# A change to a kernel

A Trainium2 kernel in raw Bass. Each change is traced through the code before it is run; then its result is given, and at the end why.

## The inputs

From the reference program:

~~~python
kernel_name = 'mk_lm_tower_d1_tok_ids512_r4_4ccd8a'
~~~

The reference program's inputs, by name, type and shape:

~~~text
x: int32 [8, 1024]
L0_tok_emb_2: float32 [25000, 128]
L0_tok_emb_3: float32 [25000, 128]
L0_tok_emb_4: float32 [25000, 128]
L0_tok_proj_w: float32 [128, 384]
L0_tok_proj_b: float32 [128]
L0_attn_w_k: float32 [128, 128]
L0_attn_w_v: float32 [128, 128]
L0_attn_w_q: float32 [128, 128]
L0_attn_W0: float32 [128, 256]
L0_attn_W1: float32 [256, 128]
L0_ffn_Wr: float32 [128, 8]
L0_ffn_br: float32 [8]
L0_ffn_W1: float32 [8, 128, 512]
L0_ffn_W2: float32 [8, 128, 512]
L0_ffn_W3: float32 [8, 512, 128]
~~~

## The kernel

This version passes the check below. Parts that the changes do not touch are left out, as marked.

~~~python
import math
from contextlib import ExitStack
import concourse.bass as bass
from concourse import mybir
P = 128
BATCH, SEQ = 8, 1024
TOK = BATCH * SEQ
D = 128
H = 256
F = 512
E = 8
NGRAM = 3
VOCAB = 25000
CHUNK = 64
NCHUNK = SEQ // CHUNK
NT = TOK // P
GT = 4
GTOK = GT * P
NG = TOK // GTOK
GPS = SEQ // GTOK
NS = NT + E - 1
ROW = 132
RSTD, NMR, SCORE = 128, 129, 130
RING = 8
WPARTS = 8
WCOLS = 2 * E * F // WPARTS
PART = 16
LAG = 6
ALPHA, LR, DECAY = 0.1, 0.01, 0.9
EPS = 1e-5
TINY = 2.0 ** -60
GRAD = -LR * 2.0 / (BATCH * CHUNK * D)
MAGIC = float(0x5F3759DF)
SKIP = float(1 << 20)
BIG = 3.0e38
def wait(eng, sem, value):
    if isinstance(value, int) and value <= 0:
        return
    eng.wait_ge(sem, value)
def tower(nc, x, emb2, emb3, emb4, proj_w, proj_b, w_k, w_v, w_q, W0, W1, Wr, br, F1, F2, F3, out):
    f32, bf16, i32 = mybir.dt.float32, mybir.dt.bfloat16, mybir.dt.int32
    f32r = mybir.dt.float32r
    ALU, ACT, AX = mybir.AluOpType, mybir.ActivationFunctionType, mybir.AxisListType.X
    tables = [emb2, emb3, emb4]
    ctx = ExitStack()
    with ctx:
        def sb(name, shape, dt=f32):
            return ctx.enter_context(nc.sbuf_tensor(name, shape, dt))
        def sem(name):
            return ctx.enter_context(nc.semaphore(name))
        colf = sb("colf", [P, P])
        colb = sb("colb", [P, P], bf16)
        rowf = sb("rowf", [P, 1])
        ident = sb("ident", [P, P])
        before = sb("before", [P, P], bf16)
# ... lines 56 to 77 left out
        with nc.sbuf_tensor("xnF_all", [P, TOK], f32) as xnF_all, nc.sbuf_tensor("up_w", [P, 2 * E * F], f32) as up_w:
# ... lines 79 to 81 left out
        f3_s = sb("f3_s", [P, E, 4, D])
# ... lines 83 to 86 left out
        work = sb("work", [P, 16384])
        at = [0]
        def carve(cols, dt=f32):
            a = at[0]
            at[0] += cols
            assert at[0] <= 16384, at[0]
            v = work[:, a:a + cols]
            return v if dt is f32 else v.bitcast(dt)
        gath = [carve(NGRAM * GTOK).rearrange("p (n t d) -> p n t d", n=NGRAM, t=GT) for _ in range(2)]
        embF = [carve(NGRAM * GTOK).rearrange("p (n c) -> p n c", n=NGRAM) for _ in range(2)]
        xnT = [carve(GTOK).rearrange("p (t d) -> p t d", t=GT) for _ in range(2)]
        xnF = [carve(GTOK) for _ in range(2)]
        act_t = carve(GT * H)
        act_f = carve(2 * GTOK)
        zsq, rz2, ez = (carve(GT * H) for _ in range(3))
        lnz = rz2
        num = carve(GT * H)
        dz = carve(GT * H)
        res_t = carve(GTOK)
        res_f = sb("res_f", [P, GTOK])
        idx_all = sb("idx_all", [P, NGRAM, NT], i32)
        idx_g = [sb(f"idx_g{k}", [P, NGRAM, GT], i32) for k in range(2)]
        stats, mv = sb("stats", [P, GT, 6]), sb("mv", [P, 2 * GT, 2])
        ve, seed, ya, yb, rstd = (sb(n, [P, 2 * GT]) for n in ("ve", "seed", "ya", "yb", "rstd"))
        nmr = sb("nmr", [P, 2 * GT])
        at[0] = 0
        x2t = [carve(GTOK).rearrange("p (t d) -> p t d", t=GT) for _ in range(2)]
        x2f = [carve(GTOK) for _ in range(2)]
        route_at = at[0]
        act2 = [carve(2 * GTOK) for _ in range(2)]
        at[0] = route_at
        fE = NT * E
        big3 = lambda v: v.rearrange("p (j e) -> p j e", e=E)
        oh_a_at = at[0]
        eqm, cand, lg2 = big3(carve(fE)), big3(carve(fE)), big3(carve(fE))
        oh01 = carve(fE, bf16).rearrange("p (j v e) -> p j v e", v=2, e=E)
        ohm = big3(carve(fE // 2, bf16))
        incl, base = big3(carve(fE)), big3(carve(fE))
        m1, m2, imax, ex, den, s0, s1, pos = (carve(NT) for _ in range(8))
        t01 = carve(2 * NT).rearrange("p (j v) -> p j v", v=2)
        slot_a, slot_b, tile_b = (carve(NT // 2, bf16) for _ in range(3))
        pos_i, a_i, b_i = (carve(NT, i32) for _ in range(3))
        ones_f = carve(NT)
        cnt_a, cnt_b, full, kk = (carve(2 * E) for _ in range(4))
        cnt = carve(E, bf16)
        drop, stay, both, cx, sc = carve(2), carve(2), carve(2), carve(1), carve(2)
        nt_f, nt_i, nt_c, first = carve(E), carve(E, i32), carve(E), carve(E)
        starts = carve(NS * E).rearrange("p (a e) -> p a e", e=E)
        tile_e = carve(NS)
        NSP = NS + 1
        oh_b = carve(NT * P // 2, bf16).rearrange("p (j b) -> p j b", b=P)
        val_a = carve(NT * NSP, bf16).rearrange("p (j v a) -> p j v a", v=2, a=NSP)
        oh_a = work[:, oh_a_at:oh_a_at + NT * NSP // 2].bitcast(bf16).rearrange("p (j a) -> p j a", a=NSP)
        assert NT * NSP // 2 <= 5 * fE
        slot_v = sb("slot_v", [P, NSP])
        val0 = sb("val0", [P, NSP])
        slot_idx = sb("slot_idx", [P, NSP, 2], i32)
        slot_if = slot_idx[:].rearrange("p a v -> p (a v)")
        exp_idx = sb("exp_idx", [P, NSP], i32)
        at[0] = 0
        got = [sb(f"got{k}", [P, ROW]) for k in range(RING)]
        idx_s = [sb(f"idx_s{k}", [P, 2], i32) for k in range(RING)]
        xg = [carve(P) for _ in range(2)]
        xg_h, xg_l = ([sb(f"xg_{w}{k}", [P, P], f32r) for k in range(2)] for w in "hl")
        u1s = [carve(F) for _ in range(2)]
        hid = [carve(F) for _ in range(2)]
        act_e = [carve(F) for _ in range(2)]
        act_eF = [carve(F) for _ in range(2)]
        outs = [carve(P) for _ in range(2)]
        HW = P + 3
        at[0] = 0
        xw = carve(HW, i32)[0:NT]
        hb, h2, h3, h4, vv, rr, tt = (carve(HW)[0:NT] for _ in range(7))
        qi = carve(HW, i32)[0:NT]
        pz = ctx.enter_context(nc.psum_tensor("pz", [P, 1024], f32))
        pa = ctx.enter_context(nc.psum_tensor("pa", [P, 1024], f32))
        pe_ = [ctx.enter_context(nc.psum_tensor(f"pe{k}", [P, 512], f32)) for k in range(2)]
        ph = ctx.enter_context(nc.psum_tensor("ph", [P, 512], f32))
        pg = ctx.enter_context(nc.psum_tensor("pg", [P, 512], f32))
        rows_d = nc.dram_tensor("rows_d", (TOK, ROW), f32).ap()
        s_x, s_w, s_f, s_row = sem("x_loaded"), sem("weights_loaded"), sem("experts_loaded"), sem("rows_stored")
        s_const, s_pool0, s_hz = sem("constants_made"), sem("iotas_made"), sem("x_zeroed")
        s_hstep, s_hash = sem("hash_step"), sem("hashes_made")
        s_hT, s_idx = sem("hashes_transposed"), sem("indices_made")
        s_wT, s_wTs, s_wkz, s_wkzs = sem("weights_transposed"), sem("weight_copies"), sem("wkz_in_psum"), sem("wkz_made")
        s_icopy = [sem(f"group_indices{k}") for k in range(2)]
        s_gath = [[sem(f"gathered{k}_{n}") for n in range(NGRAM)] for k in range(2)]
        s_eT = [sem(f"embedding_transposed{n}") for n in range(NGRAM)]
        s_eF = [sem(f"embedding_copied{n}") for n in range(NGRAM)]
        s_h0, s_h0s = sem("h0_in_psum"), sem("h0_copied")
        s_bn, s_ag, s_nw, s_xn = sem("stats_made"), sem("stats_joined"), sem("newton_step"), sem("normed")
        s_xT, s_xF, s_xall = sem("normed_transposed"), sem("normed_copied"), [sem(f"normed_kept{k}") for k in range(2)]
# ... lines 179 to 182 left out
        s_da, s_dz, s_g0 = sem("da_in_psum"), sem("dz_made"), sem("grad0_added")
        s_gz = sem("gradients_zeroed")
        s_up, s_ups = sem("update_in_psum"), sem("update_copied")
        s_q, s_a2, s_h1, s_h1s = sem("zq_in_psum"), sem("gelu2_made"), sem("h1_in_psum"), sem("h1_copied")
        s_pair = sem("pair_scales_made")
        s_bn2, s_ag2, s_nw2, s_xn2 = sem("stats2_made"), sem("stats2_joined"), sem("newton2_step"), sem("normed2")
        s_x2T, s_x2F, s_lg, s_lgs = (sem(n) for n in ("normed2_transposed", "normed2_copied", "logits_in_psum", "logits_copied"))
        s_rt, s_cready, s_top, s_rtact, s_cnt, s_rank, s_ohm, s_rows = (sem(n) for n in (
            "route_step", "choices_summed", "top_two_found", "score_exp", "choices_counted", "ranks_in_psum", "choice_ready", "rows_ready"))
        s_onehot, s_slots, s_table = sem("one_hots_made"), sem("slots_in_psum"), sem("slot_table_made")
        s_is = sem("slot_indices_copied")
        s_got = [sem(f"rows_gathered{k}") for k in range(RING)]
        s_put = [sem(f"rows_scattered{k}") for k in range(2)]
        s_wh, s_wl = sem("expert_weights_high"), sem("expert_weights_low")
        s_xgH = sem("expert_in_high")
        s_xg, s_xgT, s_xgF = sem("expert_in_normed"), sem("expert_in_transposed"), sem("expert_in_copied")
        s_u, s_u1, s_hid, s_ea, s_eaT, s_eaF = (sem(n) for n in ("up_in_psum", "up1_copied", "hidden_made", "expert_gelu", "expert_gelu_transposed", "expert_gelu_copied"))
        s_y, s_o = sem("expert_out_in_psum"), sem("expert_out_made")
        def alone(eng, sem, value):
            if not isinstance(value, int):
                value = eng.to_reg(value)
            eng.wait_ge(s_const, 1)
            eng.wait_ge(sem, value)
        NSTEP = 12
        block = ctx.enter_context(nc.Block())
        def in_pairs(eng, body, lag=0):
            for i in range(1 + lag):
                body(i, i == 0, False)
            with eng.Fori(1 + lag, NG // 2 - 1) as i:
                body(i, False, False)
            body(NG // 2 - 1, False, True)
        def in_rings(eng, body):
            n = (NS + RING - 1) // RING
            body(0, True, False)
            with eng.Fori(1, n - 1) as i:
                body(i, False, False)
            body(n - 1, False, True)
        @block.sync
        def _(sp):
            xt = x.rearrange("b (j p) -> (b j) p", p=P)
            sp.wait_ge(s_hz, 1)
            sp.dma_start(xw[:, 2:2 + P], xt).then_inc(s_x, 16)
            sp.dma_start(xw[1:NT, 0:2], xt[0:NT - 1, P - 2:P]).then_inc(s_x, 16)
            sp.dma_start(xw[0:NT - 1, 2 + P:3 + P], xt[1:NT, 0:1], allow_slow_non_contiguous=True).then_inc(s_x, 16)
            for dst, src in ((proj_s[:], proj_w), (wk_s[:], w_k), (wv_s[:], w_v), (wq_s[:], w_q), (w0_s[:], W0),
                             (w1_s[:], W1.rearrange("(c p) d -> p c d", p=P)), (wr_s[:], Wr),
                             (bias_bc[:], proj_b[None, :].to_broadcast([P, D])),
                             (br_bc[:], br[None, :].to_broadcast([P, E]))):
                sp.dma_start(dst, src).then_inc(s_w, 16)
            sp.dma_start(up_w[:, E * F:2 * E * F].rearrange("p (e f) -> p e f", e=E), F1.rearrange("e p f -> p e f")).then_inc(s_f, 16)
            sp.dma_start(up_w[:, 0:E * F].rearrange("p (e f) -> p e f", e=E), F2.rearrange("e p f -> p e f")).then_inc(s_f, 16)
            sp.dma_start(f3_s[:], F3.rearrange("e (c p) d -> p e c d", p=P)).then_inc(s_f, 16)
            def keep(i, first, last):
                for par in range(2):
                    g = 2 * i + par
                    sp.wait_ge(s_xF, g + 1)
                    sp.dma_start(xnF_all[:, bass.ds(g * GTOK, GTOK)], xnF[par]).then_inc(s_xall[par], 16)
            in_pairs(sp, keep)
            sp.wait_ge(s_rows, 1)
            sp.dma_start(rows_d.rearrange("(j p) c -> p j c", p=P), rows[:]).then_inc(s_row, 16)
        @block.gpsimd
        def _(pool):
            nc.gpsimd.memset(xw[:], 0).then_inc(s_hz, 1)
            nc.gpsimd.iota(colf[:], pattern=[[1, P]], base=0, channel_multiplier=0,
                           allow_small_or_imprecise_dtypes=True).then_inc(s_pool0, 1)
            nc.gpsimd.iota(rowf[:], pattern=[[0, 1]], base=0, channel_multiplier=1,
                           allow_small_or_imprecise_dtypes=True).then_inc(s_pool0, 1)
            pool.wait_ge(s_idx, 1)
            def gathers(i, first, last):
                for par in range(2):
                    g = 2 * i + par
                    for n in range(NGRAM):
                        wait(pool, s_eT[n], g - 1)
                    nc.gpsimd.tensor_copy(idx_g[par][:], idx_all[:, :, bass.ds(g * GT, GT)]).then_inc(s_icopy[par], 1)
                    alone(pool, s_icopy[par], i + 1)
                    for n in range(NGRAM):
                        for t in range(GT):
                            nc.gpsimd.indirect_dma_start(
                                out=gath[par][:, n, t, :], out_offset=None, in_=tables[n],
                                in_offset=bass.IndirectOffsetOnAxis(ap=idx_g[par][:, n, t:t + 1], axis=0),
                            ).then_inc(s_gath[par][n], 16)
            in_pairs(pool, gathers)
            for c in range(WPARTS):
                C = slice(c * WCOLS, (c + 1) * WCOLS)
                pool.wait_ge(s_wh, c + 1)
                nc.gpsimd.tensor_tensor(up_l[:, C], up_w[:, C], up_h[:, C].bitcast(f32), ALU.subtract).then_inc(s_wl, 1)
            pool.wait_ge(s_table, 1)
            pool.wait_ge(s_row, 16)
            def gather(a, k, i):
                if not (isinstance(a, int) and a < RING):
                    pool.wait_ge(s_put[k % 2], 16 * ((a - RING) // 2 + 1) if isinstance(a, int)
                                 else 16 * (i * (RING // 2) + (k - RING) // 2 + 1))
                nc.gpsimd.tensor_copy(idx_s[k][:], slot_if[:, bass.ds(2 * a, 2)]).then_inc(s_is, 1)
                alone(pool, s_is, a + 1)
                nc.gpsimd.indirect_dma_start(
                    out=got[k][:], out_offset=None, in_=rows_d,
                    in_offset=bass.IndirectOffsetOnAxis(ap=idx_s[k][:, 0:1], axis=0)).then_inc(s_got[k], 16)
            def scatter(a, k):
                alone(pool, s_o, a + 1)
                nc.gpsimd.indirect_dma_start(
                    out=out.rearrange("b s d -> (b s) d"), in_=outs[k % 2],
                    out_offset=bass.IndirectOffsetOnAxis(ap=idx_s[k][:, 1:2], axis=0), in_offset=None,
                    bounds_check=TOK - 1, oob_is_err=False).then_inc(s_put[k % 2], 16)
            def move(i, first, last):
                for k in range(RING):
                    a = RING * i + k
                    if not (last and a >= NS):
                        gather(a, k, i)
                    if not (first and k < LAG):
                        scatter(a - LAG, (k - LAG) % RING)
            in_rings(pool, move)
            n = (NS + RING - 1) // RING
            for a in range(n * RING - LAG, NS):
                scatter(a, a % RING)
            for par in range(2):
                pool.wait_ge(s_put[par], 16 * ((NS - par + 1) // 2))
        @block.scalar
        def _(act):
            act.wait_ge(s_w, 16 * 9)
            nc.scalar.mul(nwv[:], wv_s[:], -1.0).then_inc(s_wTs, 1)
            act.wait_ge(s_wT, 1)
            nc.scalar.copy(projT[:], pz[:, 0:NGRAM * D].rearrange("p (n d) -> p n d", n=NGRAM)).then_inc(s_wTs, 1)
            nc.scalar.copy(wkT[:], pa[:, 0:D]).then_inc(s_wTs, 1)
            nc.scalar.copy(wqT[:], pa[:, D:2 * D]).then_inc(s_wTs, 1)
            nc.scalar.copy(w1T[:], pa[:, 2 * D:2 * D + H]).then_inc(s_wTs, 1)
            act.wait_ge(s_wkz, 1)
            nc.scalar.copy(wkz[:], ph[:, 0:H]).then_inc(s_wkzs, 1)
            def emb_copy(g, par, n):
                lo = (0 if par else 1 if n < 2 else 2)
                hi = GTOK - (1 if par and n > 0 else 0)
                act.wait_ge(s_eT[n], g + 1)
                wait(act, s_h0, g - 1)
                nc.scalar.copy(embF[par][:, n, lo:hi], pe_[(NGRAM * par + n) % 2][:, lo:hi]).then_inc(s_eF[n], 1)
            def normed_copy(g, par, i):
                act.wait_ge(s_xT, g + 1)
                wait(act, s_m, 2 * (g - 1))
                wait(act, s_xall[par], 16 * i)
                nc.scalar.copy(xnF[par], ph[:]).then_inc(s_xF, 1)
            act.wait_ge(s_const, 1)
            emb_copy(0, 0, 0)
            emb_copy(0, 0, 2)
            normed_copy(0, 0, 0)
            def slot(g, par, i, is_first, has1, has2):
# ... lines 326 to 333 left out
                wait(act, s_m, 2 * g)
                nc.scalar.copy(act_f, pa[:]).then_inc(s_aF, 1)
                if has2:
                    emb_copy(g + 2, par, 0)
# ... lines 338 to 348 left out
                nc.scalar.activation(ez, zsq, ACT.Exp, scale=-0.5).then_inc(s_e, 1)
            def memory(i, first, last):
                slot(2 * i, 0, i, first, True, not last)
                slot(2 * i + 1, 1, i, False, not last, not last)
            in_pairs(act, memory)
            pq = [pz, pa]
            def queries_gelu(g, par):
                act.wait_ge(s_q, g + 1)
                wait(act, s_h1, g - 1)
                nc.scalar.activation(act2[par], pq[par][:], ACT.Gelu).then_inc(s_a2, 1)
            def norm2(g, par, pairs):
                alone(act, s_pair, pairs)
                wait(act, s_x2T, g - 1)
                for t in range(GT):
                    c = par * GT + t
                    ins = nc.scalar.activation(x2t[par][:, t, :], rowsf[:, bass.ds((g * GT + t) * ROW, D)],
                                               ACT.Identity, bias=nmr[:, c:c + 1], scale=rstd[:, c:c + 1])
                ins.then_inc(s_xn2, 1)
            def x2_copy(g, par):
                act.wait_ge(s_x2T, g + 1)
                wait(act, s_lg, g - 1)
                nc.scalar.copy(x2f[par], pe_[par][:]).then_inc(s_x2F, 1)
            queries_gelu(0, 0)
            def recall(i, first, last):
                queries_gelu(2 * i + 1, 1)
                if not (isinstance(i, int) and i < 2):
                    x2_copy(2 * i - 3, 1)
                if not first:
                    norm2(2 * i - 2, 0, i)
                    norm2(2 * i - 1, 1, i)
                if not last:
                    queries_gelu(2 * i + 2, 0)
                if not first:
                    x2_copy(2 * i - 2, 0)
# ... lines 383 to 385 left out
                norm2(NG - 2 + par, par, NG // 2)
            for par in range(2):
                x2_copy(NG - 2 + par, par)
            act.wait_ge(s_f, 48)
            for c in range(WPARTS):
                C = slice(c * WCOLS, (c + 1) * WCOLS)
                nc.scalar.copy(up_h[:, C], up_w[:, C]).then_inc(s_wh, 1)
            act.wait_ge(s_top, 1)
            nc.scalar.activation(ex, den, ACT.Exp).then_inc(s_rtact, 1)
            act.wait_ge(s_table, 1)
            def norm_rows(a, k, turn):
                act.wait_ge(s_got[k], 16 * (turn + 1))
                wait(act, s_xgT, a - 1)
                nc.scalar.activation(xg[k % 2], got[k][:, 0:D], ACT.Identity, bias=got[k][:, NMR:NMR + 1],
                                     scale=got[k][:, RSTD:RSTD + 1]).then_inc(s_xg, 1)
            norm_rows(0, 0, 0)
            norm_rows(1, 1, 0)
            def experts(i, first, last):
                for k in range(RING):
                    a = RING * i + k
                    if last and a >= NS:
                        continue
                    if not (last and a + 2 >= NS):
                        norm_rows(a + 2, (k + 2) % RING, i + (k + 2) // RING)
                    act.wait_ge(s_u, 2 * a + 1)
                    wait(act, s_hid, a - 1)
                    nc.scalar.copy(u1s[k % 2], (pz, pa)[k % 2][:, 0:F]).then_inc(s_u1, 1)
                    act.wait_ge(s_hid, a + 1)
                    wait(act, s_eaT, a - 1)
# ... lines 415 to 417 left out
        def _(dve):
            v = nc.vector
            steps = {}
            def link(ins, s):
                steps[s] = steps.get(s, 0) + 1
                ins.then_inc(s, 1)
                dve.wait_ge(s, steps[s])
# ... lines 425 to 439 left out
            for par in range(2):
                for n in range(NGRAM):
                    lo, hi = (0, 2 if n == 2 else 1) if par == 0 else (GTOK - 1, GTOK)
                    if par == 0 or n > 0:
                        ins = v.memset(embF[par][:, n, lo:hi], 0.0)
            ins.then_inc(s_const, 1)
            def mod(dst, src, done=s_hstep):
                link(v.tensor_scalar(qi, src, 1.0 / VOCAB, None, ALU.mult), s_hstep)
                link(v.scalar_tensor_tensor(rr, qi, -float(VOCAB), src, ALU.mult, ALU.add), s_hstep)
                link(v.tensor_scalar(tt, rr, 0.0, float(VOCAB), ALU.is_lt, ALU.mult), s_hstep)
                link(v.tensor_tensor(rr, rr, tt, ALU.add), s_hstep)
                link(v.tensor_scalar(tt, rr, float(VOCAB), -float(VOCAB), ALU.is_ge, ALU.mult), s_hstep)
                link(v.tensor_tensor(dst, rr, tt, ALU.add), done)
            dve.wait_ge(s_x, 48)
            link(v.tensor_copy(vv, xw), s_hstep)
            mod(hb, vv)
            prev = hb
            for cur in (h2, h3, h4):
                link(v.tensor_copy(vv[:, 0:1], prev[:, 0:1]), s_hstep)
                link(v.scalar_tensor_tensor(vv[:, 1:HW], prev[:, 0:HW - 1], 64.0, hb[:, 1:HW], ALU.mult, ALU.add), s_hstep)
                mod(cur, vv, s_hash if cur is h4 else s_hstep)
                prev = cur
            dve.wait_ge(s_hT, 1)
            v.tensor_copy(idx_all[:], pg[:, 0:NGRAM * NT].rearrange("p (n j) -> p n j", n=NGRAM)).then_inc(s_idx, 1)
            def newton(var, n, g, s, between=None):
                k = [0]
                ve_, se, ya_, yb_, r_ = (t[:, 0:n] for t in (ve, seed, ya, yb, rstd))
                def step(ins):
                    k[0] += 1
                    ins.then_inc(s, 1)
                    dve.wait_ge(s, g * NSTEP + k[0])
                step(v.tensor_scalar(ve_, var, EPS, None, ALU.add))
                step(v.tensor_scalar(se.bitcast(i32), ve_.bitcast(i32), 1, None, ALU.arith_shift_right))
                step(v.tensor_scalar(r_.bitcast(i32), se.bitcast(i32), -1.0, MAGIC, ALU.mult, ALU.add))
                for r in range(3):
                    step(v.scalar_tensor_tensor(ya_, r_, -0.5, ve_, ALU.mult, ALU.mult))
                    step(v.tensor_tensor(yb_, ya_, r_, ALU.mult))
                    step(v.scalar_tensor_tensor(r_, yb_, 1.5, r_, ALU.add, ALU.mult))
                    if r == 0 and between is not None:
                        between()
                assert k[0] == NSTEP
            def bn(g, s_in, s_a, s_b, at_=0):
                alone(dve, s_in, g + 1)
                for t in range(GT):
                    ins = v.bn_stats(stats[:, t, :], rowsf[:, bass.ds((g * GT + t) * ROW, D)])
                ins.then_inc(s_a, 1)
                alone(dve, s_a, g + 1)
                for t in range(GT):
                    ins = v.bn_aggr(mv[:, at_ + t, :], stats[:, t, :])
                ins.then_inc(s_b, 1)
                dve.wait_ge(s_b, g + 1)
            def emb_copy(g, par):
                lo, hi = (1, GTOK) if par == 0 else (0, GTOK - 1)
                dve.wait_ge(s_eT[1], g + 1)
                wait(dve, s_h0, g - 1)
                v.tensor_copy(embF[par][:, 1, lo:hi], pe_[(NGRAM * par + 1) % 2][:, lo:hi]).then_inc(s_eF[1], 1)
            def h0_rows(g):
                dve.wait_ge(s_h0, g + 1)
                v.tensor_tensor(rows[:, bass.ds(g * GT, GT), 0:D], ph[:].rearrange("p (t d) -> p t d", t=GT),
                                bias_bc[:].unsqueeze(1).to_broadcast([P, GT, D]), ALU.add).then_inc(s_h0s, 1)
                bn(g, s_h0s, s_bn, s_ag)
            def norm(g, par):
                wait(dve, s_g0, g - 1)
                for t in range(GT):
                    ins = v.tensor_scalar(xnT[par][:, t, :], rowsf[:, bass.ds((g * GT + t) * ROW, D)],
                                          mv[:, t, 0:1], rstd[:, t:t + 1], ALU.subtract, ALU.mult)
                ins.then_inc(s_xn, 1)
# ... lines 507 to 513 left out
            def residual(g, par, h):
                dve.wait_ge(s_m, 2 * g + h + 1)
                v.tensor_tensor(res_t[:, h * H:(h + 1) * H].rearrange("p (t d) -> p t d", t=2),
                                pa[:, h * GTOK:h * GTOK + H].rearrange("p (t d) -> p t d", t=2),
                                decay[:, par, 2 * h:2 * h + 2].unsqueeze(2).to_broadcast([P, 2, D]), ALU.mult).then_inc(s_res, 1)
            def slot(g, par, is_first, has1, has2):
                if is_first:
# ... lines 521 to 548 left out
                v.tensor_tensor(dz, num, pa[:], ALU.mult).then_inc(s_dz, 1)
            def memory(i, first, last):
                slot(2 * i, 0, first, True, not last)
                slot(2 * i + 1, 1, False, not last, not last)
            in_pairs(dve, memory)
            dve.wait_ge(s_g0, NG)
            dve.wait_ge(s_g1, NG)
            v.tensor_copy(g0raw[:], pg[:, 0:H]).then_inc(s_ups, 1)
            v.tensor_copy(g1T[:], pg[:, H:2 * H]).then_inc(s_ups, 1)
            dve.wait_ge(s_up, 1)
            v.scalar_tensor_tensor(fw0[:], w0_s[:], 1.0 - ALPHA, ph[:, 0:H], ALU.mult, ALU.add).then_inc(s_ups, 1)
# ... lines 560 to 562 left out
            dve.wait_ge(s_up, 3)
            v.tensor_copy(wqz[:], pe_[1][:, 0:H]).then_inc(s_ups, 1)
            def logits_copy(g):
                dve.wait_ge(s_lg, g + 1)
                v.tensor_tensor(logits[:, bass.ds(g * GT, GT), :], pg[:, 0:GT * E].rearrange("p (t e) -> p t e", t=GT),
                                br_bc[:].unsqueeze(1).to_broadcast([P, GT, E]), ALU.add).then_inc(s_lgs, 1)
            def recall(i, first, last):
                for par in range(2):
                    g = 2 * i + par
# ... lines 572 to 587 left out
            def red(dst, src, op):
                return v.tensor_reduce(dst, src, AX, op)
            def top_two(J, counts):
                n = J.stop - J.start
                b3 = lambda a: a.unsqueeze(2).to_broadcast([P, n, E])
                iota = iota_m[:].unsqueeze(1).to_broadcast([P, n, E])
                lg = logits[:, J, :]
                for c, m in ((0, m1), (1, m2)):
                    t, oh = t01[:, J, c], oh01[:, J, c, :]
                    rt(red(m[:, J], lg, ALU.max))
                    rt(v.tensor_tensor(eqm[:, J, :], lg, b3(m[:, J]), ALU.is_equal))
                    rt(v.tensor_tensor(cand[:, J, :], eqm[:, J, :], iota, ALU.mult))
                    rt(red(t, cand[:, J, :], ALU.min))
                    rt(v.tensor_tensor(oh, cand[:, J, :], b3(t), ALU.is_equal))
                    if c == 0:
                        rt(v.scalar_tensor_tensor(lg2[:, J, :], oh, -BIG, lg, ALU.mult, ALU.add))
                        lg = lg2[:, J, :]
                rt(red(counts, oh01[:, J, :, :].rearrange("p j v e -> p (v e) j"), ALU.add))
            logits_copy(NG - 4)
            logits_copy(NG - 3)
            early = (NG - 2) * GT
            dve.wait_ge(s_lgs, NG - 2)
            top_two(slice(0, early), cnt_a)
            rt(v.memset(ones_f, 1.0))
            rt(v.tensor_copy(tile_b, colf[:, 0:NT]))
            logits_copy(NG - 2)
            logits_copy(NG - 1)
            dve.wait_ge(s_lgs, NG)
            top_two(slice(early, NT), cnt_b)
            link(v.tensor_tensor(cnt, cnt_a, cnt_b, ALU.add), s_cready)
            link(v.tensor_tensor(den, m2, m1, ALU.subtract), s_top)
            rt(v.tensor_tensor(imax, t01[:, :, 0], t01[:, :, 1], ALU.max))
            L = slice(NT - 1, NT)
            dve.wait_ge(s_cnt, 1)
            rt(v.tensor_scalar(full, pz[:, 0:2 * E], float(TOK), None, ALU.is_ge))
            rt(v.tensor_tensor(kk, full, oh01[:, NT - 1, :, :].rearrange("p v e -> p (v e)"), ALU.mult))
            rt(red(drop, kk.rearrange("p (v e) -> p v e", v=2), ALU.add))
# ... lines 625 to 659 left out
            rt(v.tensor_tensor(base, incl, pa[:, 0:fE].rearrange("p (j e) -> p j e", e=E), ALU.add))
            rt(v.tensor_tensor(base, base, nt_f.unsqueeze(1).to_broadcast([P, NT, E]), ALU.add))
            rt(v.tensor_tensor(base, base, ohm, ALU.mult))
            rt(red(pos, base, ALU.add))
            rt(v.tensor_copy(pos_i, pos))
            rt(v.tensor_scalar(a_i, pos_i, 7, None, ALU.arith_shift_right))
            rt(v.tensor_scalar(b_i, pos_i, P - 1, None, ALU.bitwise_and))
            rt(v.tensor_copy(slot_a, a_i))
            rt(v.tensor_copy(slot_b, b_i))
            wb = colb[:].unsqueeze(1)
            for q in range(NT // PART):
                J = slice(q * PART, (q + 1) * PART)
                across = lambda a, n: a[:, J].unsqueeze(2).to_broadcast([P, PART, n])
                rt(v.tensor_tensor(oh_a[:, J, :], wb[:, :, 0:NSP].to_broadcast([P, PART, NSP]), across(slot_a, NSP), ALU.is_equal))
                v.tensor_tensor(oh_b[:, J, :], wb.to_broadcast([P, PART, P]), across(slot_b, P), ALU.is_equal)
                v.tensor_tensor(val_a[:, J, 0, :], oh_a[:, J, :], across(tile_b, NSP), ALU.mult)
                v.tensor_scalar(val_a[:, J, 1, :], oh_a[:, J, :], rowp1[:], None, ALU.mult).then_inc(s_onehot, 1)
            rt(v.tensor_tensor(starts, colf[:, 0:NS].unsqueeze(2).to_broadcast([P, NS, E]),
                               first.unsqueeze(1).to_broadcast([P, NS, E]), ALU.is_ge))
            rt(v.tensor_reduce(tile_e, starts, AX, ALU.add))
            rt(v.tensor_scalar(exp_idx[:, 0:NS], tile_e, -1.0, None, ALU.add))
            dve.wait_ge(s_slots, 1)
            rt(v.tensor_copy(slot_v[:], pe_[0][:, NSP:2 * NSP]))
            rt(v.scalar_tensor_tensor(slot_v[:], pe_[0][:, 0:NSP], float(P), slot_v[:], ALU.mult, ALU.add))
            rt(v.tensor_scalar(slot_idx[:, :, 0], slot_v[:], -1.0, 0.0, ALU.add, ALU.max))
            rt(v.tensor_scalar(val0[:], slot_v[:], 0.0, SKIP, ALU.is_equal, ALU.mult))
            link(v.scalar_tensor_tensor(slot_idx[:, :, 1], slot_v[:], -1.0, val0[:], ALU.add, ALU.add), s_table)
            def in_copy(a, k):
                dve.wait_ge(s_xgT, a + 1)
                wait(dve, s_u, 2 * a - 2)
                v.tensor_copy(xg_h[k % 2][:], ph[:, 0:P]).then_inc(s_xgH, 1)
                dve.wait_ge(s_xgH, a + 1)
                v.tensor_tensor(xg_l[k % 2][:], ph[:, 0:P], xg_h[k % 2][:].bitcast(f32), ALU.subtract).then_inc(s_xgF, 1)
            def gelu_copy(a, k):
                dve.wait_ge(s_eaT, a + 1)
                wait(dve, s_y, a - 1)
                v.tensor_copy(act_eF[k % 2], pe_[0][:]).then_inc(s_eaF, 1)
            def out_rows(a, k, i):
                dve.wait_ge(s_y, a + 1)
                if isinstance(a, int):
                    wait(dve, s_put[k % 2], 16 * ((a - 2) // 2 + 1))
                else:
                    dve.wait_ge(s_put[k % 2], 16 * (i * (RING // 2) + (k - 2) // 2 + 1))
                r = got[k % RING]
                v.scalar_tensor_tensor(outs[k % 2], pe_[1][:, 0:D], r[:, SCORE:SCORE + 1], r[:, 0:D],
                                       ALU.mult, ALU.add).then_inc(s_o, 1)
            in_copy(0, 0)
            in_copy(1, 1)
            def experts(i, first_, last_):
                for k in range(RING):
# ... lines 710 to 715 left out
                    if not (first_ and k < 1) and not (last_ and a - 1 >= NS):
                        gelu_copy(a - 1, k - 1)
                    if not (last_ and a + 2 >= NS):
                        in_copy(a + 2, k + 2)
                    if not (first_ and k < 2) and not (last_ and a - 2 >= NS):
                        out_rows(a - 2, k - 2, i)
            in_rings(dve, experts)
            n = (NS + RING - 1) // RING
            for a in range(n * RING - 2, NS):
                out_rows(a, a % RING, 0)
        @block.tensor
        def _(pe):
            mm, tr = nc.tensor.matmul, nc.tensor.transpose
            pe.wait_ge(s_const, 1)
            pe.wait_ge(s_w, 16 * 9)
            for n in range(NGRAM):
                tr(pz[:, n * D:(n + 1) * D], proj_s[:, n * D:(n + 1) * D], ident[:])
            tr(pa[:, 0:D], wk_s[:], ident[:])
            tr(pa[:, D:2 * D], wq_s[:], ident[:])
            tr(pa[:, 2 * D:3 * D], w1_s[:, 0, :], ident[:])
            tr(pa[:, 3 * D:4 * D], w1_s[:, 1, :], ident[:]).then_inc(s_wT, 1)
            pe.wait_ge(s_hash, 1)
            tr(pg[:, 0:NT], h2[:, 2:2 + P], ident[0:NT, 0:NT])
            tr(pg[:, NT:2 * NT], h3[:, 3:3 + P], ident[0:NT, 0:NT])
            tr(pg[:, 2 * NT:3 * NT], h4[:, 3:3 + P], ident[0:NT, 0:NT]).then_inc(s_hT, 1)
            pe.wait_ge(s_wTs, 5)
            mm(ph[:, 0:H], wkT[:], w0_s[:], start=True, stop=True).then_inc(s_wkz, 1)
            pe.wait_ge(s_idx, 1)
            pe.wait_ge(s_wkzs, 1)
            def emb_T(g, par, i, which=range(NGRAM)):
                for n in which:
                    pe.wait_ge(s_gath[par][n], 16 * GT * (i + 1))
                    wait(pe, s_eF[(n + 1) % NGRAM], g if n < 2 else g + 1)
                    for t in range(GT):
                        ins = tr(pe_[(NGRAM * par + n) % 2][:, t * P:(t + 1) * P], gath[par][:, n, t, :], ident[:])
                    ins.then_inc(s_eT[n], 1)
            def h0_mm(g, par):
                for n in range(NGRAM):
                    pe.wait_ge(s_eF[n], g + 1)
                wait(pe, s_xF, g)
                for t in range(GT):
                    for n in range(NGRAM):
                        ins = mm(ph[:, t * P:(t + 1) * P], embF[par][:, n, t * P:(t + 1) * P], projT[:, n, :],
                                 start=(n == 0), stop=(n == NGRAM - 1))
                ins.then_inc(s_h0, 1)
            def xn_T(g, par):
                pe.wait_ge(s_xn, g + 1)
                for t in range(GT):
                    ins = tr(ph[:, t * P:(t + 1) * P], xnT[par][:, t, :], ident[:])
                ins.then_inc(s_xT, 1)
            def grad0(g, par, start):
                pe.wait_ge(s_dz, g + 1)
                for t in range(GT):
                    ins = mm(pg[:, 0:H], xnT[par][:, t, :], dz[:, t * H:(t + 1) * H],
                             start=False, stop=False, skip_group_check=True)
                ins.then_inc(s_g0, 1)
# ... lines 772 to 774 left out
            def slot(g, par, i, is_first, has1, has2):
# ... lines 776 to 793 left out
                for h in range(2):
                    for t in (2 * h, 2 * h + 1):
                        T = slice(t * P, (t + 1) * P)
# ... lines 797 to 820 left out
                if has2:
                    h0_mm(g + 2, par)
            def memory(i, first, last):
                slot(2 * i, 0, i, first, True, not last)
                slot(2 * i + 1, 1, i, False, not last, not last)
# ... lines 826 to 829 left out
            tr(pe_[0][:, 0:D], g1T[:, 0:D], ident[:])
            tr(pe_[0][:, D:H], g1T[:, D:H], ident[:]).then_inc(s_up, 1)
            pe.wait_ge(s_ups, 3)
            mm(pe_[1][:, 0:H], wqT[:], fw0[:], start=True, stop=True).then_inc(s_up, 1)
            pe.wait_ge(s_ups, 5)
            for par in range(2):
                pe.wait_ge(s_xall[par], 16 * (NG // 2))
            pq = [pz, pa]
            def query(g, par):
                wait(pe, s_a2, g - 1)
                for c in range(2):
                    ins = mm(pq[par][:, c * GTOK:(c + 1) * GTOK], wqz[:, c * P:(c + 1) * P],
                             xnF_all[:, bass.ds(g * GTOK, GTOK)], start=True, stop=True)
                ins.then_inc(s_q, 1)
            def x2_T(g, par):
                pe.wait_ge(s_xn2, g + 1)
                wait(pe, s_x2F, g)
                for t in range(GT):
                    ins = tr(pe_[par][:, t * P:(t + 1) * P], x2t[par][:, t, :], ident[:])
                ins.then_inc(s_x2T, 1)
            def logit_mm(g, par):
                pe.wait_ge(s_x2F, g + 1)
                wait(pe, s_lgs, g)
                for t in range(GT):
                    ins = mm(pg[:, t * E:(t + 1) * E], x2f[par][:, t * P:(t + 1) * P], wr_s[:], start=True, stop=True)
                ins.then_inc(s_lg, 1)
            def h1_mm(g, par):
                pe.wait_ge(s_a2, g + 1)
                wait(pe, s_h1s, g)
                for t in range(GT):
                    for c in range(2):
                        ins = mm(ph[:, t * P:(t + 1) * P], act2[par][:, c * GTOK + t * P:c * GTOK + (t + 1) * P],
                                 fw1[:, c, :], start=(c == 0), stop=(c == 1))
                ins.then_inc(s_h1, 1)
            query(0, 0)
            def recall(i, first, last):
                behind = not (isinstance(i, int) and i < 2)
                query(2 * i + 1, 1)
# ... lines 868 to 887 left out
            mm(pz[:, 0:E], ones_bf[:], cnt[:, 0:E], start=True, stop=True)
            mm(pz[:, E:2 * E], ones_bf[:], cnt[:, 0:E], start=True, stop=False)
            mm(pz[:, E:2 * E], ones_bf[:], cnt[:, E:2 * E], start=False, stop=True).then_inc(s_cnt, 1)
            pe.wait_ge(s_ohm, 1)
            mm(pa[:, 512:512 + fE], ones_bf[:], ohm, start=True, stop=True)
            mm(pa[:, 0:fE], before[:], ohm, start=True, stop=True).then_inc(s_rank, 1)
            for j in range(NT):
                if j % PART == 0:
                    pe.wait_ge(s_onehot, j // PART + 1)
                ins = mm(pe_[0][:, 0:2 * NSP], oh_b[:, j, :], val_a[:, j, :, :].rearrange("p v a -> p (v a)"),
                         start=(j == 0), stop=(j == NT - 1))
            ins.then_inc(s_slots, 1)
            pe.wait_ge(s_wl, WPARTS)
            pe.wait_ge(s_table, 1)
            def in_T(a, k):
                pe.wait_ge(s_xg, a + 1)
                wait(pe, s_xgF, a)
                tr(ph[:, 0:P], xg[k % 2], ident[:]).then_inc(s_xgT, 1)
            def expert_of(a):
                return pe.value_load(exp_idx[0:1, bass.ds(a, 1)], min_val=0, max_val=E - 1)
            def down(a, k, e):
                pe.wait_ge(s_eaF, a + 1)
                wait(pe, s_o, a)
                for c in range(4):
                    ins = mm(pe_[1][:, 0:D], act_eF[k % 2][:, c * P:(c + 1) * P], f3_f[:, bass.ds(e * F + c * D, D)],
                             start=(c == 0), stop=(c == 3))
                ins.then_inc(s_y, 1)
            def gelu_T(a, k):
                pe.wait_ge(s_ea, a + 1)
                wait(pe, s_eaF, a)
                for c in range(4):
                    ins = tr(pe_[0][:, c * P:(c + 1) * P], act_e[k % 2][:, c * P:(c + 1) * P], ident[:])
                ins.then_inc(s_eaT, 1)
            in_T(0, 0)
            in_T(1, 1)
            def experts(i, first, last):
                e = {0: expert_of(RING * i)}
                for k in range(RING):
                    a = RING * i + k
                    if not (last and a >= NS):
# ... lines 928 to 931 left out
                        for h in range(2):
                            W = bass.ds(e[k] * F + h * E * F, F)
# ... lines 934 to 951 left out
_INS = ['x', 'L0_tok_emb_2', 'L0_tok_emb_3', 'L0_tok_emb_4', 'L0_tok_proj_w', 'L0_tok_proj_b', 'L0_attn_w_k',
        'L0_attn_w_v', 'L0_attn_w_q', 'L0_attn_W0', 'L0_attn_W1', 'L0_ffn_Wr', 'L0_ffn_br', 'L0_ffn_W1',
        'L0_ffn_W2', 'L0_ffn_W3']
_OUTS = [((BATCH, SEQ, D), 'float32')]
def kernel(**inputs):
# ... lines 957 to 962 left out
    for name in _INS:
        a = _np.ascontiguousarray(inputs[name])
        arrays[f"in_{name}_dram"] = a
        args.append(nc.dram_tensor(f"in_{name}_dram", a.shape, _mybir.dt.from_np(a.dtype), kind="ExternalInput").ap())
    for i, (shape, dtype) in enumerate(_OUTS):
        dt = _mybir.dt.from_np(_np.dtype(dtype))
        args.append(nc.dram_tensor(f"out_{i}_dram", shape, dt, kind="ExternalOutput").ap())
# ... lines 970 to 973 left out
~~~

## The check

Each version is built for the chip and then run in the instruction-level simulator with its race detector on. The run must end, and the outputs must be finite and agree with the reference within bounds. A version can fail by a data race, a semaphore race, a deadlock, NaN or inf, wrong values, a read of memory that it has not written, or a refusal by the build. The simulator fills memory that was never written with NaN and refuses most reads of bytes that still belong to an earlier tile.

## Change 1, to the kernel above

~~~diff
--- before.py
+++ after.py
@@ -101,6 +101,7 @@
         zsq, rz2, ez = (carve(GT * H) for _ in range(3))
         lnz = rz2
         num = carve(GT * H)
+        late_at = at[0]
         dz = carve(GT * H)
         res_t = carve(GTOK)
         res_f = sb("res_f", [P, GTOK])
@@ -124,7 +125,7 @@
         incl, base = big3(carve(fE)), big3(carve(fE))
         m1, m2, imax, ex, den, s0, s1, pos = (carve(NT) for _ in range(8))
         t01 = carve(2 * NT).rearrange("p (j v) -> p j v", v=2)
-        slot_a, slot_b, tile_b = (carve(NT // 2, bf16) for _ in range(3))
+        slot_a, slot_b = (carve(NT // 2, bf16) for _ in range(2))
         pos_i, a_i, b_i = (carve(NT, i32) for _ in range(3))
         ones_f = carve(NT)
         cnt_a, cnt_b, full, kk = (carve(2 * E) for _ in range(4))
@@ -154,7 +155,7 @@
         act_eF = [carve(F) for _ in range(2)]
         outs = [carve(P) for _ in range(2)]
         HW = P + 3
-        at[0] = 0
+        at[0] = late_at
         xw = carve(HW, i32)[0:NT]
         hb, h2, h3, h4, vv, rr, tt = (carve(HW)[0:NT] for _ in range(7))
         qi = carve(HW, i32)[0:NT]
@@ -166,7 +167,7 @@
         rows_d = nc.dram_tensor("rows_d", (TOK, ROW), f32).ap()
         s_x, s_w, s_f, s_row = sem("x_loaded"), sem("weights_loaded"), sem("experts_loaded"), sem("rows_stored")
         s_const, s_pool0, s_hz = sem("constants_made"), sem("iotas_made"), sem("x_zeroed")
-        s_hstep, s_hash = sem("hash_step"), sem("hashes_made")
+        s_hstep, s_hash = sem("hash_step"), [sem(f"hash_made{n}") for n in range(NGRAM)]
         s_hT, s_idx = sem("hashes_transposed"), sem("indices_made")
         s_wT, s_wTs, s_wkz, s_wkzs = sem("weights_transposed"), sem("weight_copies"), sem("wkz_in_psum"), sem("wkz_made")
         s_icopy = [sem(f"group_indices{k}") for k in range(2)]
@@ -189,6 +190,7 @@
         s_x2T, s_x2F, s_lg, s_lgs = (sem(n) for n in ("normed2_transposed", "normed2_copied", "logits_in_psum", "logits_copied"))
         s_rt, s_cready, s_top, s_rtact, s_cnt, s_rank, s_ohm, s_rows = (sem(n) for n in (
             "route_step", "choices_summed", "top_two_found", "score_exp", "choices_counted", "ranks_in_psum", "choice_ready", "rows_ready"))
+        s_oha, s_val = sem("tile_one_hots_made"), sem("tile_numbers_made")
         s_onehot, s_slots, s_table = sem("one_hots_made"), sem("slots_in_psum"), sem("slot_table_made")
         s_is = sem("slot_indices_copied")
         s_got = [sem(f"rows_gathered{k}") for k in range(RING)]
@@ -229,15 +231,15 @@
                              (bias_bc[:], proj_b[None, :].to_broadcast([P, D])),
                              (br_bc[:], br[None, :].to_broadcast([P, E]))):
                 sp.dma_start(dst, src).then_inc(s_w, 16)
-            sp.dma_start(up_w[:, E * F:2 * E * F].rearrange("p (e f) -> p e f", e=E), F1.rearrange("e p f -> p e f")).then_inc(s_f, 16)
-            sp.dma_start(up_w[:, 0:E * F].rearrange("p (e f) -> p e f", e=E), F2.rearrange("e p f -> p e f")).then_inc(s_f, 16)
-            sp.dma_start(f3_s[:], F3.rearrange("e (c p) d -> p e c d", p=P)).then_inc(s_f, 16)
             def keep(i, first, last):
                 for par in range(2):
                     g = 2 * i + par
                     sp.wait_ge(s_xF, g + 1)
                     sp.dma_start(xnF_all[:, bass.ds(g * GTOK, GTOK)], xnF[par]).then_inc(s_xall[par], 16)
             in_pairs(sp, keep)
+            sp.dma_start(up_w[:, E * F:2 * E * F].rearrange("p (e f) -> p e f", e=E), F1.rearrange("e p f -> p e f")).then_inc(s_f, 16)
+            sp.dma_start(up_w[:, 0:E * F].rearrange("p (e f) -> p e f", e=E), F2.rearrange("e p f -> p e f")).then_inc(s_f, 16)
+            sp.dma_start(f3_s[:], F3.rearrange("e (c p) d -> p e c d", p=P)).then_inc(s_f, 16)
             sp.wait_ge(s_rows, 1)
             sp.dma_start(rows_d.rearrange("(j p) c -> p j c", p=P), rows[:]).then_inc(s_row, 16)
         @block.gpsimd
@@ -247,15 +249,20 @@
                            allow_small_or_imprecise_dtypes=True).then_inc(s_pool0, 1)
             nc.gpsimd.iota(rowf[:], pattern=[[0, 1]], base=0, channel_multiplier=1,
                            allow_small_or_imprecise_dtypes=True).then_inc(s_pool0, 1)
-            pool.wait_ge(s_idx, 1)
             def gathers(i, first, last):
                 for par in range(2):
                     g = 2 * i + par
                     for n in range(NGRAM):
                         wait(pool, s_eT[n], g - 1)
-                    nc.gpsimd.tensor_copy(idx_g[par][:], idx_all[:, :, bass.ds(g * GT, GT)]).then_inc(s_icopy[par], 1)
-                    alone(pool, s_icopy[par], i + 1)
+                    if not (first and par == 0):
+                        pool.wait_ge(s_idx, NGRAM)
+                        nc.gpsimd.tensor_copy(idx_g[par][:], idx_all[:, :, bass.ds(g * GT, GT)]).then_inc(s_icopy[par], 1)
+                        alone(pool, s_icopy[par], i + (NGRAM if par == 0 else 1))
                     for n in range(NGRAM):
+                        if first and par == 0:
+                            pool.wait_ge(s_idx, n + 1)
+                            nc.gpsimd.tensor_copy(idx_g[0][:, n, :], idx_all[:, n, 0:GT]).then_inc(s_icopy[0], 1)
+                            alone(pool, s_icopy[0], n + 1)
                         for t in range(GT):
                             nc.gpsimd.indirect_dma_start(
                                 out=gath[par][:, n, t, :], out_offset=None, in_=tables[n],
@@ -298,12 +305,19 @@
                 pool.wait_ge(s_put[par], 16 * ((NS - par + 1) // 2))
         @block.scalar
         def _(act):
+            def indices(n):
+                act.wait_ge(s_hT, n + 1)
+                nc.scalar.copy(idx_all[:, n, :], hT[n][:, 0:NT]).then_inc(s_idx, 1)
+            hT = (pg, pe_[0], pe_[1])
+            indices(0)
             act.wait_ge(s_w, 16 * 9)
             nc.scalar.mul(nwv[:], wv_s[:], -1.0).then_inc(s_wTs, 1)
             act.wait_ge(s_wT, 1)
             nc.scalar.copy(projT[:], pz[:, 0:NGRAM * D].rearrange("p (n d) -> p n d", n=NGRAM)).then_inc(s_wTs, 1)
+            indices(1)
             nc.scalar.copy(wkT[:], pa[:, 0:D]).then_inc(s_wTs, 1)
             nc.scalar.copy(wqT[:], pa[:, D:2 * D]).then_inc(s_wTs, 1)
+            indices(2)
             nc.scalar.copy(w1T[:], pa[:, 2 * D:2 * D + H]).then_inc(s_wTs, 1)
             act.wait_ge(s_wkz, 1)
             nc.scalar.copy(wkz[:], ph[:, 0:H]).then_inc(s_wkzs, 1)
@@ -392,6 +406,11 @@
                 nc.scalar.copy(up_h[:, C], up_w[:, C]).then_inc(s_wh, 1)
             act.wait_ge(s_top, 1)
             nc.scalar.activation(ex, den, ACT.Exp).then_inc(s_rtact, 1)
+            for q in range(NT // PART):
+                act.wait_ge(s_oha, q + 1)
+                for j in range(q * PART, (q + 1) * PART):
+                    ins = nc.scalar.mul(val_a[:, j, 0, :], oh_a[:, j, :], float(j))
+                ins.then_inc(s_val, 1)
             act.wait_ge(s_table, 1)
             def norm_rows(a, k, turn):
                 act.wait_ge(s_got[k], 16 * (turn + 1))
@@ -451,16 +470,13 @@
                 link(v.tensor_scalar(tt, rr, float(VOCAB), -float(VOCAB), ALU.is_ge, ALU.mult), s_hstep)
                 link(v.tensor_tensor(dst, rr, tt, ALU.add), done)
             dve.wait_ge(s_x, 48)
-            link(v.tensor_copy(vv, xw), s_hstep)
-            mod(hb, vv)
+            link(v.tensor_copy(hb, xw), s_hstep)
             prev = hb
-            for cur in (h2, h3, h4):
+            for n, cur in enumerate((h2, h3, h4)):
                 link(v.tensor_copy(vv[:, 0:1], prev[:, 0:1]), s_hstep)
                 link(v.scalar_tensor_tensor(vv[:, 1:HW], prev[:, 0:HW - 1], 64.0, hb[:, 1:HW], ALU.mult, ALU.add), s_hstep)
-                mod(cur, vv, s_hash if cur is h4 else s_hstep)
+                mod(cur, vv, s_hash[n])
                 prev = cur
-            dve.wait_ge(s_hT, 1)
-            v.tensor_copy(idx_all[:], pg[:, 0:NGRAM * NT].rearrange("p (n j) -> p n j", n=NGRAM)).then_inc(s_idx, 1)
             def newton(var, n, g, s, between=None):
                 k = [0]
                 ve_, se, ya_, yb_, r_ = (t[:, 0:n] for t in (ve, seed, ya, yb, rstd))
@@ -609,7 +625,6 @@
             dve.wait_ge(s_lgs, NG - 2)
             top_two(slice(0, early), cnt_a)
             rt(v.memset(ones_f, 1.0))
-            rt(v.tensor_copy(tile_b, colf[:, 0:NT]))
             logits_copy(NG - 2)
             logits_copy(NG - 1)
             dve.wait_ge(s_lgs, NG)
@@ -669,10 +684,11 @@
             wb = colb[:].unsqueeze(1)
             for q in range(NT // PART):
                 J = slice(q * PART, (q + 1) * PART)
-                across = lambda a, n: a[:, J].unsqueeze(2).to_broadcast([P, PART, n])
-                rt(v.tensor_tensor(oh_a[:, J, :], wb[:, :, 0:NSP].to_broadcast([P, PART, NSP]), across(slot_a, NSP), ALU.is_equal))
-                v.tensor_tensor(oh_b[:, J, :], wb.to_broadcast([P, PART, P]), across(slot_b, P), ALU.is_equal)
-                v.tensor_tensor(val_a[:, J, 0, :], oh_a[:, J, :], across(tile_b, NSP), ALU.mult)
+                v.tensor_tensor(oh_a[:, J, :], wb[:, :, 0:NSP].to_broadcast([P, PART, NSP]),
+                                slot_a[:, J].unsqueeze(2).to_broadcast([P, PART, NSP]), ALU.is_equal).then_inc(s_oha, 1)
+                v.tensor_tensor(oh_b[:, J, :], wb.to_broadcast([P, PART, P]),
+                                slot_b[:, J].unsqueeze(2).to_broadcast([P, PART, P]), ALU.is_equal)
+                dve.wait_ge(s_oha, q + 1)
                 v.tensor_scalar(val_a[:, J, 1, :], oh_a[:, J, :], rowp1[:], None, ALU.mult).then_inc(s_onehot, 1)
             rt(v.tensor_tensor(starts, colf[:, 0:NS].unsqueeze(2).to_broadcast([P, NS, E]),
                                first.unsqueeze(1).to_broadcast([P, NS, E]), ALU.is_ge))
@@ -727,6 +743,11 @@
         def _(pe):
             mm, tr = nc.tensor.matmul, nc.tensor.transpose
             pe.wait_ge(s_const, 1)
+            hT = (pg, pe_[0], pe_[1])
+            def hash_T(n, h):
+                pe.wait_ge(s_hash[n], 1)
+                tr(hT[n][:, 0:NT], h, ident[0:NT, 0:NT]).then_inc(s_hT, 1)
+            hash_T(0, h2[:, 2:2 + P])
             pe.wait_ge(s_w, 16 * 9)
             for n in range(NGRAM):
                 tr(pz[:, n * D:(n + 1) * D], proj_s[:, n * D:(n + 1) * D], ident[:])
@@ -734,13 +755,11 @@
             tr(pa[:, D:2 * D], wq_s[:], ident[:])
             tr(pa[:, 2 * D:3 * D], w1_s[:, 0, :], ident[:])
             tr(pa[:, 3 * D:4 * D], w1_s[:, 1, :], ident[:]).then_inc(s_wT, 1)
-            pe.wait_ge(s_hash, 1)
-            tr(pg[:, 0:NT], h2[:, 2:2 + P], ident[0:NT, 0:NT])
-            tr(pg[:, NT:2 * NT], h3[:, 3:3 + P], ident[0:NT, 0:NT])
-            tr(pg[:, 2 * NT:3 * NT], h4[:, 3:3 + P], ident[0:NT, 0:NT]).then_inc(s_hT, 1)
+            hash_T(1, h3[:, 3:3 + P])
+            hash_T(2, h4[:, 3:3 + P])
             pe.wait_ge(s_wTs, 5)
             mm(ph[:, 0:H], wkT[:], w0_s[:], start=True, stop=True).then_inc(s_wkz, 1)
-            pe.wait_ge(s_idx, 1)
+            pe.wait_ge(s_idx, NGRAM)
             pe.wait_ge(s_wkzs, 1)
             def emb_T(g, par, i, which=range(NGRAM)):
                 for n in which:
@@ -894,6 +913,7 @@
             for j in range(NT):
                 if j % PART == 0:
                     pe.wait_ge(s_onehot, j // PART + 1)
+                    pe.wait_ge(s_val, j // PART + 1)
                 ins = mm(pe_[0][:, 0:2 * NSP], oh_b[:, j, :], val_a[:, j, :, :].rearrange("p v a -> p (v a)"),
                          start=(j == 0), stop=(j == NT - 1))
             ins.then_inc(s_slots, 1)
~~~

### Trace

1. Hunks in the diff's order.
   - `late_at` is recorded before `dz`.
   - `tile_b` leaves the routing carve.
   - The hash buffers `xw`, `hb`..`qi` start at `late_at` instead of 0.
   - `s_hash` becomes three semaphores; `s_oha` and `s_val` are new.
   - SP issues the F1, F2, F3 loads after `keep`.
   - Pool's group 0 copies and gathers one n-gram at a time; `s_icopy[0]` counts change.
   - ACT gains `indices(n)` from `pg`, `pe_[0]`, `pe_[1]` into `idx_all`.
   - ACT makes `val_a[:, j, 0, :]` by scalar multiplies.
   - DVE drops the first `mod`, the `s_hT` wait with the `idx_all` copy, the `tile_b` copy and one multiply.
   - PE transposes each hash on its own, waits `s_idx` for 3, and adds an `s_val` wait.

2. Hash placement. The first carve gives gath 0..3072, embF to 6144, xnT to 7168, xnF to 8192, `act_t` to 9216, `act_f` to 10240, three of 1024 to 13312, `num` to 14336. So `late_at` = 14336. Nine buffers of 131 columns end at 15515, under 16384. They lie over `dz` (14336..15360) and the start of `res_t` (15360..15872). Could `dz` or `res_t` be written while PE still reads h4? `v.tensor_tensor(dz, num, pa[:], ALU.mult)` and `residual` follow matmuls that PE issues after `pe.wait_ge(s_idx, NGRAM)`; that count needs ACT to have read the third transpose. Closed. The move is also needed: gath[0] can now fill while DVE still computes h3 and h4, and the old bytes at 0 were gath's.

3. Hash arithmetic. `link(v.tensor_copy(hb, xw), s_hstep)` converts int32 to fp32 without reducing. Each later value is 64·prev + hb, then reduced. Reduction commutes with that sum, so the hash is equal while the sum stays below 2^24 (the Vector engine page of the Trainium skill states that integers are exact below that). With prev under 25000, 64·prev is about 1.6 million, and token ids that index this vocabulary do not come near the bound, on the first round either. `vv` is no longer filled whole: column 0 is written by the copy from `prev`, columns 1..130 by the next line, so all 131 are defined before `mod`. `xw` is zeroed whole before its DMAs.

4. Hash semaphores. `mod(cur, vv, s_hash[n])` takes each semaphore to 1 and `link` waits for 1. PE waits `s_hash[n]` for 1. h2 and h3 are only read afterwards; the scratch is reused under DVE's linked chain.

5. PE and ACT order at the start. PE: transpose h2 (`s_hT` 1), weights, `s_wT`, h3 (2), h4 (3), then `s_wTs` 5. ACT: `indices(0)` at 1, mul, `s_wT`, projT, `indices(1)` at 2, two copies, `indices(2)` at 3, w1T. The copies still total five. PE never waits for ACT before its third transpose, so no cycle forms. Banks: ACT reads `pg` while PE writes pz and pa; it reads `pe_[0]` while PE may write `pe_[1]`, a different bank. `emb_T` rewrites `pe_` only after `s_idx` is 3. ScalarE may read PSUM, and its int32 result goes to SBUF with whole-number values.

6. DVE lost its `s_hT` wait; does a later DVE access to `pg` depend on it? The name of `s_gz` suggests a zeroing of the gradient banks, but no printed line raises or waits on it. If such a zeroing follows `emb_copy` or `h0_rows`, the waits on `s_eT` or `s_h0` come after PE's `s_idx` wait and order it. Whether the omitted lines hold one cannot be read, so this stays a residual risk. The PSUM page of the Trainium skill says that a zeroed region with no first_mm gives the same sum either way, if zeroing is what `s_gz` marks.

7. Pool, group 0. n=0: `s_idx` 1, copy, `s_icopy[0]` 1, wait 1, four gathers; n=1 and n=2 reach 2 and 3. Group 1: `s_idx` 3, `s_icopy[1]` 1, wait i+1 = 1. Group 2 (i=1): the count becomes 4, and the wait is i+3 = 4. The last pair i=7: 10 against 10. Overwriting `idx_g[0]` at i=1 still follows the `s_eT[n]` waits for g-1 = 1, that is the transposes of group 0. ACT's slice n of `idx_all` is not the slice Pool copies before `s_idx` n+1.

8. Expert loads. The only printed `s_f` wait is ACT's 48 after recall; SP reaches the loads after sixteen `s_xF` values that need no expert weights. Formerly these buffers were filled from the start, so a later fill adds no overlap with earlier tenants that the printed lines show. f3 reaches PE's experts through `s_wl`, `s_wh`, then `s_f`. No cycle.

9. Routing carve. `route_at` is 2048; `oh_a` spans 2304 columns to 4352, exactly up to `incl`. After the removal of 32 columns, `oh_b` occupies 7088..11184 and `val_a` 11184..15792; the total shrinks. No printed use of `tile_b` remains.

10. One-hots. For q=0 DVE writes `oh_a` (`s_oha` 1), `oh_b`, waits `s_oha` 1, writes half 1 of `val_a`, and increments `s_onehot`. ACT waits `s_oha` 1 and writes half 0 for j 0..15, the last increment giving `s_val` 1. The halves are disjoint 72-element runs. The multiplier is j, the value `colf` gave `tile_b`, at most 63 and exact in bf16. q=1 and q=3 repeat with 2 and 4. The PE waits `s_onehot` and `s_val` at each 16th j. Could ACT's read of `oh_a` meet the later `hid` write at 2048..2304? That needs `s_table`, which needs `s_slots`, which needs `s_val` 4. ScalarE's queue is strict FIFO by the PSUM page, so `s_val` on the last multiply covers the group.

11. ACT blocks on `s_oha` before `s_table`. Its Exp increment `s_rtact` comes first, and DVE waits directly on nothing later from ACT in the printed lines before `s_table`. PE's slot matmuls need ACT only through `s_val`. No deadlock.

12. No fault follows from the printed lines. The riskiest new accesses are the early gathers into gath[0] during hashing, closed by `at[0] = late_at`, and ACT's half of `val_a`, closed by `pe.wait_ge(s_val, j // PART + 1)`. A possible zeroing of `pg` in the omitted lines is the main doubt. The forecast is a pass.

Verdict before the run: it passes the check (chance of passing: 85 in 100).

### Result

The version passed the check.

## Why change 1 passed

A near version failed with a data race:

~~~text
RaceCondition: Single-core race (core 0)
WRITE(work) without proper synchronization with prior op READ(work) which is DVE instruction #41, but this WRITE is only synchronized with DVE instructions through #39. The current op is SDMA packets on SWDGE queue 0 (qPoolDynamic) engines 0,1,2,3,4,5,6,7,8,9,10,11,12,13,14,15 (#1 on engine 0).
[cut]
~~~

From that version to this one:

~~~diff
--- before.py
+++ after.py
@@ -102,4 +102,5 @@
         lnz = rz2
         num = carve(GT * H)
+        late_at = at[0]
         dz = carve(GT * H)
         res_t = carve(GTOK)
@@ -155,5 +156,5 @@
         outs = [carve(P) for _ in range(2)]
         HW = P + 3
-        at[0] = 0
+        at[0] = late_at
         xw = carve(HW, i32)[0:NT]
         hb, h2, h3, h4, vv, rr, tt = (carve(HW)[0:NT] for _ in range(7))
~~~

The riskiest change is that the group 0 gathers start early. Pool now needs only `pool.wait_ge(s_idx, n + 1)`, so the first gathers follow the first hash (`s_hash[0]`, PE's transpose, ACT's copy) while DVE still computes `h3` and `h4`.

The line that keeps this right is `at[0] = late_at`. It puts the nine hash buffers at columns 14336 to 15515 of `work`, over `dz` and the start of `res_t`; `gath[0]` keeps columns 0 to 1536. The later writers of `dz` and `res_t` follow PE's `pe.wait_ge(s_idx, NGRAM)`.

The near version has `at[0] = 0`, so those buffers fill columns 0 to 1179, inside `gath[0]`. The four n=0 gathers write columns 0 to 512: `xw`, `hb`, `h2` and most of `h3`. The message names a write to `work` by SWDGE packets against a read by DVE instruction #41, synchronized only through #39. That read is likely of `hb`, which `h3` and `h4` still need.

The rule, from the message and the code: a wait on the first hash orders only the DVE work before it, so later reads need other bytes or a later wait. The near version was not run on a chip.

The trace in hindsight. Step 2 decided it: it placed the buffers at 14336 to 15515, noted that the old bytes belonged to `gath`, and closed the reuse of `dz` and `res_t` through `s_idx`. Recounting the carves, `s_icopy[0]` (10 against 10), the routing columns to 15792 and the five `s_wTs` increments gives the same values.

Step 6 rested on left-out lines, for a possible zeroing of `pg`; the run settles that doubt for the simulator only. Step 3 assumed that token ids lie within the vocabulary; the run settles this for the drawn inputs. Step 8's buffers are also partly unprinted, and the run reported no overlap there.

To carry over. When a wait for a whole result is split so that a DMA can start after the first part, list the scratch that the remaining parts still read and check that the DMA's destination does not share its bytes.
